# A change to a kernel

A Trainium2 kernel in Tile for eight cores. Each change is traced through the code before it is run; then its result is given, and at the end why.

## The reference

~~~python
import numpy as np
import jax
import jax.numpy as jnp
def _softmax(x, axis=-1):
    return jax.nn.softmax(x, axis=axis)
def _gelu(x):
    return jax.nn.gelu(x, approximate=True)
def _silu(x):
    return jax.nn.silu(x)
def _sigmoid(x):
    return jax.nn.sigmoid(x)
def _layernorm(x, axis=-1, eps=1e-05):
    m = jnp.mean(x, axis=axis, keepdims=True)
    v = jnp.var(x, axis=axis, keepdims=True)
    return (x - m) / jnp.sqrt(v + eps)
def _scatter_add(tgt, idx, src, axis=0):
    return tgt.at[idx].add(src)
def _segment_sum(src, seg, n):
    return jax.ops.segment_sum(src, seg, n)
kernel_name = 'mk_prb_d1_jaxref_r8_0222c1'
def setup_float32(seed: int=0):
    np.random.seed(seed)
    _w = jnp.asarray
    def _L0_attn_setup():
        import jax, jax.numpy as jnp
        import numpy as np
        D_MODEL = 256
        N_HEADS = 16
        HEAD_DIM = D_MODEL // N_HEADS
        NEG_BIG = -1e+30
        key = jax.random.key(0)
        ks = jax.random.split(key, 9)
        B, T = (2, 256)
        s_in = 1.0 / np.sqrt(D_MODEL)
        s_hd = 1.0 / np.sqrt(D_MODEL)
        return {'q_input': jax.random.normal(ks[0], (B, T, D_MODEL), dtype=jnp.float32), 'Wq': jax.random.normal(ks[1], (D_MODEL, D_MODEL), dtype=jnp.float32) * s_in, 'bq': jnp.zeros((D_MODEL,), dtype=jnp.float32), 'Wk': jax.random.normal(ks[2], (HEAD_DIM, D_MODEL), dtype=jnp.float32) * s_in, 'bk': jnp.zeros((HEAD_DIM,), dtype=jnp.float32), 'Wv': jax.random.normal(ks[3], (HEAD_DIM, D_MODEL), dtype=jnp.float32) * s_in, 'bv': jnp.zeros((HEAD_DIM,), dtype=jnp.float32), 'Wo': jax.random.normal(ks[4], (D_MODEL, D_MODEL), dtype=jnp.float32) * s_hd, 'bo': jnp.zeros((D_MODEL,), dtype=jnp.float32)}
    _L0_attn_in = _L0_attn_setup()
    def _L0_ffn_setup():
        import jax, jax.numpy as jnp
        import numpy as np
        H = 256
        M = 176
        E = 32
        TOPK = 6
        G = 8
        TOPK_G = 4
        SH = 2
        B, S = (1, 128)
        key = jax.random.key(0)
        ks = jax.random.split(key, 9)
        sc = 0.02
        return {'x': jax.random.normal(ks[0], (B, S, H), dtype=jnp.float32), 'w_router': jax.random.normal(ks[1], (H, E), dtype=jnp.float32) * sc, 'corr_bias': jax.random.normal(ks[2], (E,), dtype=jnp.float32) * 0.1, 'gate_w': jax.random.normal(ks[3], (E, H, M), dtype=jnp.float32) * sc, 'up_w': jax.random.normal(ks[4], (E, H, M), dtype=jnp.float32) * sc, 'down_w': jax.random.normal(ks[5], (E, M, H), dtype=jnp.float32) * sc, 'sh_gate_w': jax.random.normal(ks[6], (H, M * SH), dtype=jnp.float32) * sc, 'sh_up_w': jax.random.normal(ks[7], (H, M * SH), dtype=jnp.float32) * sc, 'sh_down_w': jax.random.normal(ks[8], (M * SH, H), dtype=jnp.float32) * sc}
    _L0_ffn_in = _L0_ffn_setup()
    _d = {'L0_attn_q_input': _L0_attn_in['q_input'], 'L0_attn_Wq': _L0_attn_in['Wq'], 'L0_attn_bq': _L0_attn_in['bq'], 'L0_attn_Wk': _L0_attn_in['Wk'], 'L0_attn_bk': _L0_attn_in['bk'], 'L0_attn_Wv': _L0_attn_in['Wv'], 'L0_attn_bv': _L0_attn_in['bv'], 'L0_attn_Wo': _L0_attn_in['Wo'], 'L0_attn_bo': _L0_attn_in['bo'], 'L0_ffn_w_router': _L0_ffn_in['w_router'], 'L0_ffn_corr_bias': _L0_ffn_in['corr_bias'], 'L0_ffn_gate_w': _L0_ffn_in['gate_w'], 'L0_ffn_up_w': _L0_ffn_in['up_w'], 'L0_ffn_down_w': _L0_ffn_in['down_w'], 'L0_ffn_sh_gate_w': _L0_ffn_in['sh_gate_w'], 'L0_ffn_sh_up_w': _L0_ffn_in['sh_up_w'], 'L0_ffn_sh_down_w': _L0_ffn_in['sh_down_w']}
    _x0 = _d['L0_attn_q_input']
    _d['L0_attn_q_input'] = jax.random.normal(jax.random.fold_in(jax.random.key(0), 1), (4, 512, 256), dtype=_x0.dtype)
    del _x0
    return _d
def reference_float32(L0_attn_q_input, L0_attn_Wq, L0_attn_bq, L0_attn_Wk, L0_attn_bk, L0_attn_Wv, L0_attn_bv, L0_attn_Wo, L0_attn_bo, L0_ffn_w_router, L0_ffn_corr_bias, L0_ffn_gate_w, L0_ffn_up_w, L0_ffn_down_w, L0_ffn_sh_gate_w, L0_ffn_sh_up_w, L0_ffn_sh_down_w):
    def _L0_attn_ref(q_input, Wq, bq, Wk, bk, Wv, bv, Wo, bo):
        import jax, jax.numpy as jnp
        import numpy as np
        D_MODEL = 256
        N_HEADS = 16
        HEAD_DIM = D_MODEL // N_HEADS
        NEG_BIG = -1e+30
        B, T, _ = q_input.shape
        scale = 1.0 / np.sqrt(HEAD_DIM)
        q = (q_input @ Wq.T + bq).reshape(B, T, N_HEADS, HEAD_DIM).transpose(0, 2, 1, 3)
        k = q_input @ Wk.T + bk
        v = q_input @ Wv.T + bv
        pos = jnp.arange(T)
        mask = pos[None, :] < pos[:, None]
        scores = jnp.einsum('bhtd,bsd->bhts', q, k) * scale
        scores = jnp.where(mask[None, None, :, :], scores, NEG_BIG)
        attn = jax.nn.softmax(scores, axis=-1)
        row_valid = jnp.any(mask, axis=-1)
        attn = attn * row_valid[None, None, :, None].astype(attn.dtype)
        out = jnp.einsum('bhts,bsd->bhtd', attn, v)
        out = out.transpose(0, 2, 1, 3).reshape(B, T, D_MODEL)
        out = out @ Wo.T + bo
        return out
    def _L0_ffn_ref(x, w_router, corr_bias, gate_w, up_w, down_w, sh_gate_w, sh_up_w, sh_down_w):
        import jax, jax.numpy as jnp
        import numpy as np
        H = 256
        M = 176
        E = 32
        TOPK = 6
        G = 8
        TOPK_G = 4
        SH = 2
        B, S = (1, 128)
        b, s, h = x.shape
        xf = x.reshape(-1, h)
        T = xf.shape[0]
        logits = xf @ w_router
        scores = jax.nn.sigmoid(logits)
        sfc = scores + corr_bias
        grp = sfc.reshape(T, G, E // G)
        top2, _ = jax.lax.top_k(grp, 2)
        group_scores = top2.sum(-1)
        _, gidx = jax.lax.top_k(group_scores, TOPK_G)
        group_mask = jax.nn.one_hot(gidx, G, dtype=jnp.float32).sum(axis=1) > 0
        score_mask = jnp.repeat(group_mask, E // G, axis=1)
        masked = jnp.where(score_mask, sfc, -jnp.inf)
        _, topk_idx = jax.lax.top_k(masked, TOPK)
        topk_w = jnp.take_along_axis(scores, topk_idx, axis=1)
        combine = jnp.zeros((T, E), dtype=x.dtype).at[jnp.arange(T)[:, None], topk_idx].add(topk_w)
        g = jnp.einsum('th,ehm->etm', xf, gate_w)
        u = jnp.einsum('th,ehm->etm', xf, up_w)
        eo = jnp.einsum('etm,emh->eth', jax.nn.silu(g) * u, down_w)
        routed = jnp.einsum('te,eth->th', combine, eo)
        shared = jax.nn.silu(xf @ sh_gate_w) * (xf @ sh_up_w) @ sh_down_w
        return (routed + shared).reshape(b, s, h)
    x = L0_attn_q_input
    xn = _layernorm(x, axis=-1)
    x = x + _L0_attn_ref(xn, L0_attn_Wq, L0_attn_bq, L0_attn_Wk, L0_attn_bk, L0_attn_Wv, L0_attn_bv, L0_attn_Wo, L0_attn_bo) + _L0_ffn_ref(xn, L0_ffn_w_router, L0_ffn_corr_bias, L0_ffn_gate_w, L0_ffn_up_w, L0_ffn_down_w, L0_ffn_sh_gate_w, L0_ffn_sh_up_w, L0_ffn_sh_down_w)
    return x
_drawn_inputs = setup_float32
def setup_float32(seed=0):
    import zlib
    import numpy as np
    out = dict(_drawn_inputs(seed))
    spreads = {'L0_attn_bq': (0.0, 0.594),
     'L0_attn_bk': (0.0, 0.8),
     'L0_attn_bv': (0.0, 0.1),
     'L0_attn_bo': (0.0, 0.1)}
    factors = {'L0_ffn_w_router': 4.273,
     'L0_ffn_corr_bias': 3.63,
     'L0_ffn_gate_w': 3.04,
     'L0_ffn_up_w': 3.011,
     'L0_ffn_down_w': 3.015,
     'L0_ffn_sh_gate_w': 2.975,
     'L0_ffn_sh_up_w': 2.924,
     'L0_ffn_sh_down_w': 2.929}
    for name, (base, spread) in spreads.items():
        noise = np.random.default_rng([zlib.crc32(name.encode()), seed]).standard_normal(out[name].shape)
        drawn = base * np.exp(spread * noise) if base else spread * noise
        out[name] = jnp.asarray(drawn.astype(out[name].dtype))
    for name, factor in factors.items():
        out[name] = (out[name] * factor).astype(out[name].dtype)
    return out
def setup_inputs():
    return {k: jnp.asarray(v).astype(jnp.bfloat16) for k, v in setup_float32(0).items()}
def reference(**inputs):
    out = reference_float32(**{k: v.astype(jnp.float32) for k, v in inputs.items()})
    return jax.tree.map(lambda v: v.astype(jnp.bfloat16), out)
~~~

## The kernel

This version passes the check below.

~~~python
import concourse.bass as bass
import concourse.tile as tile
from concourse import mybir
from concourse.masks import make_identity
BF = mybir.dt.bfloat16
F32 = mybir.dt.float32
ALU = mybir.AluOpType
ACT = mybir.ActivationFunctionType
AX = mybir.AxisListType
T = 512
NT = 4
D = 256
E = 32
EL = 16
M = 176
NH = 8
JG = 11
JR = 2 * JG
JT = JR + 2
SAFE2 = 4900.0
ALL8 = [list(range(8))]
PE, DVE, ACTE, POOL, SP = (mybir.EngineType.PE, mybir.EngineType.DVE, mybir.EngineType.Activation, mybir.EngineType.Pool, mybir.EngineType.SP)
def input_shard_spec():
    b = ("core_a", "core_b")
    return {
        "L0_attn_q_input": (b, None, None),
        "L0_attn_Wq": ("hbm", None),
        "L0_attn_bq": ("hbm",),
        "L0_attn_Wo": (None, "hbm"),
        "L0_ffn_gate_w": ("hbm", None, None),
        "L0_ffn_up_w": ("hbm", None, None),
        "L0_ffn_down_w": ("hbm", None, None),
        "L0_ffn_sh_gate_w": (None, "hbm"),
        "L0_ffn_sh_up_w": (None, "hbm"),
        "L0_ffn_sh_down_w": ("hbm", None),
    }
def kernel(tc, ins, outs):
    nc = tc.nc
    out = outs[0]
    x_d = ins["L0_attn_q_input"]
    with (
        tc.sbuf_pool(name="const", bufs=1) as cp,
        tc.sbuf_pool(name="wts", bufs=1) as wp,
        tc.sbuf_pool(name="act", bufs=1) as ap,
        tc.sbuf_pool(name="small", bufs=1) as sp,
        tc.sbuf_pool(name="work", bufs=4) as kp,
        tc.manual_schedule(),
    ):
        x_sb = ap.tile([128, NT, D], BF, name="x_sb")
        xr = x_d[0, :, :].rearrange("(n p) d -> p n d", p=128)
        wq_sb = wp.tile([128, D], BF, name="wq_sb")
        wkv_sb = wp.tile([32, D], BF, name="wkv_sb")
        wr = wp.tile([128, 2, E], BF, name="wr")
        gw = wp.tile([128, 2, EL + 1, M], BF, name="gw")
        uw = wp.tile([128, 2, EL + 1, M], BF, name="uw")
        dw = wp.tile([128, JT, D], BF, name="dw")
        cbias = wp.tile([128, E], BF, name="cbias")
        wo_sb = wp.tile([128, 2, 128], BF, name="wo_sb")
        bo_b = wp.tile([128, D], BF, name="bo_b")
        nc.sync.dma_start(out=x_sb[:, 0:2, :], in_=xr[:, 0:2, :])
        nc.scalar.dma_start(out=x_sb[:, 2:4, :], in_=xr[:, 2:4, :])
        nc.sync.dma_start(out=wq_sb[:], in_=ins["L0_attn_Wq"][:, :])
        nc.scalar.dma_start(out=wkv_sb[0:16, :], in_=ins["L0_attn_Wk"][:, :])
        nc.gpsimd.dma_start(out=wkv_sb[16:32, :], in_=ins["L0_attn_Wv"][:, :])
        nc.scalar.preload_act_table_set("natural_log_exp_and_others")
        nc.sync.dma_start(out=gw[:, :, EL, :], in_=ins["L0_ffn_sh_gate_w"][:, :].rearrange("(p k) m -> p k m", k=2))
        nc.sync.dma_start(out=uw[:, :, EL, :], in_=ins["L0_ffn_sh_up_w"][:, :].rearrange("(p k) m -> p k m", k=2))
        bv_b = wp.tile([128, 17], BF, name="bv_b")
        nc.vector.memset(bv_b[:], 1.0)
        nc.sync.dma_start(out=wr[:], in_=ins["L0_ffn_w_router"][:, :].rearrange("(p k) e -> p k e", k=2))
        nc.sync.dma_start(out=bv_b[:, 0:16], in_=ins["L0_attn_bv"][:].partition_broadcast(128))
        nc.sync.dma_start(out=cbias[:], in_=ins["L0_ffn_corr_bias"][:].partition_broadcast(128))
        for g in range(2):
            for w, nm in ((gw, "L0_ffn_gate_w"), (uw, "L0_ffn_up_w")):
                for k in range(2):
                    nc.sync.dma_start(out=w[:, k, g * 8 : (g + 1) * 8, :],
                                      in_=ins[nm][g * 8 : (g + 1) * 8, :, :].rearrange("e (p k) m -> k p e m", k=2)[k])
        for g in range(2):
            nc.sync.dma_start(out=dw[:, g * JG : (g + 1) * JG, :],
                              in_=ins["L0_ffn_down_w"][g * 8 : (g + 1) * 8, :, :].rearrange("e m h -> (e m) h").rearrange("(p j) h -> p j h", j=JG))
        nc.sync.dma_start(out=dw[:, JR, :], in_=ins["L0_ffn_sh_down_w"][0:128, :])
        nc.sync.dma_start(out=dw[0:48, JR + 1, :], in_=ins["L0_ffn_sh_down_w"][128:176, :])
        wqT = wp.tile([128, 2, 2, 4, 32], BF, name="wqT")
        wkT = wp.tile([128, 2, 4, 32], BF, name="wkT")
        wvT = wp.tile([128, 2, 17], BF, name="wvT")
        bq_r = wp.tile([1, 2, 4, 32], BF, name="bq_r")
        bk_r = wp.tile([1, 4, 32], BF, name="bk_r")
        ones = cp.tile([128, 128], BF, name="ones")
        eps = sp.tile([128, 1], F32, name="eps")
        nc.vector.memset(ones[:], 1.0)
        nc.vector.memset(wqT[:], 0.0)
        nc.vector.memset(bq_r[:], 0.0)
        nc.vector.memset(bk_r[:], 0.0)
        nc.vector.memset(bk_r[:, :, 16:17], 1.0)
        nc.vector.memset(eps[:], 1e-5)
        nc.vector.memset(wkT[:], 0.0)
        nc.vector.memset(wvT[:], 0.0)
        kz = ap.tile([128, 4, T], BF, name="kz")
        nc.vector.memset(kz[:], 0.0)
        ident = cp.tile([128, 128], BF, name="ident")
        make_identity(nc, ident[:])
        nc.gpsimd.dma_start(out=bq_r[:, :, :, 0:16], in_=ins["L0_attn_bq"][:].rearrange("(o s j d) -> o (s j) d", o=1, s=2, j=4))
        nc.gpsimd.dma_start(out=bk_r[:, :, 0:16], in_=ins["L0_attn_bk"][:].unsqueeze(0).unsqueeze(0).broadcast_to([1, 4, 16]))
        hsel = sp.tile([128, 4], BF, name="hsel")
        with nc.allow_low_precision("0 / 1 sums"):
            nc.vector.tensor_reduce(out=hsel[:], in_=ident[:].rearrange("p (j d) -> p j d", d=32), axis=AX.X, op=ALU.add)
        nmask = cp.tile([128, 128], F32, name="nmask")
        nc.gpsimd.memset(nmask[:], 0.0)
        nc.gpsimd.affine_select(out=nmask[:], in_=nmask[:], pattern=[[-1, 128]], base=0, channel_multiplier=1,
                                compare_op=ALU.is_gt, fill=-1e30)
        mpad = ap.tile([128, NT, 4, 32], BF, name="mpad")
        nc.gpsimd.memset(mpad[:], 0.0)
        nc.gpsimd.dma_start(out=wo_sb[:], in_=ins["L0_attn_Wo"][:, :].rearrange("(n p) h -> p n h", p=128))
        nc.gpsimd.dma_start(out=bo_b[:], in_=ins["L0_attn_bo"][:].partition_broadcast(128))
        shw = wp.tile([128, 2, 112], BF, name="shw")
        nc.gpsimd.memset(shw[:, :, 48:64], 0.0)
        nc.gpsimd.tensor_copy(out=shw[:, :, 0:48], in_=gw[:, :, EL, 128:176])
        nc.gpsimd.tensor_copy(out=shw[:, :, 64:112], in_=uw[:, :, EL, 128:176])
        pid = nc.gpsimd.partition_id()
        e_lo = (pid % 2) * EL
        stats = sp.tile([128, NT, 6], F32, name="stats")
        mv = sp.tile([128, NT, 2], F32, name="mv")
        rstd = sp.tile([128, NT], F32, name="rstd")
        xn = ap.tile([128, NT, D], BF, name="xn")
        xnT = ap.tile([128, 2, T], BF, name="xnT")
        xT = ap.tile([128, 2, T], BF, name="xT")
        qT = ap.tile([128, 2, T], BF, name="qT")
        sq = ap.tile([128, 3, T], BF, name="sq")
        v1 = ap.tile([128, NT, 17], BF, name="v1")
        woT = wp.tile([128, D], BF, name="woT")
        bcol = sp.tile([128, 3], F32, name="bcol")
        lgs = sp.tile([128, NT + 1, E], F32, name="lgs")
        flag = sp.tile([128, 1], mybir.dt.int32, name="flag")
        at = ap.tile([128, NT, 128], BF, name="at")
        hT = ap.tile([128, JT, T], BF, name="hT")
        cB = ap.tile([128, 2, T], BF, name="cB")
        mrow = sp.tile([128, NT, 4], F32, name="mrow")
        def square(eng, i, t):
            eng.tensor_tensor(out=sq[:, i, :], in0=t, in1=t, op=ALU.mult)
        with tc.psum_pool(name="ps_p", bufs=1) as pp:
            xn_ps = [pp.tile([128, 2, 2, 128], BF, name=f"xn_ps{m}", tag="ab"[m]) for m in range(2)]
            warm = pp.tile([128, T], F32, name="warm", tag="c")
            xt_ps = [pp.tile([128, 2, 2, 128], BF, name=f"xt_ps{m}", tag="de"[m]) for m in range(2)]
            b_ps = pp.tile([128, 3], F32, name="b_ps", tag="f")
            k_ps = pp.tile([128, T], F32, name="k_ps", tag="g")
            w_ps = pp.tile([128, 2, 256], BF, name="w_ps", tag="h")
            def warmup(n):
                for i in range(n):
                    nc.tensor.matmul(warm[:], lhsT=ones[:], rhs=ones[:].unsqueeze(1).broadcast_to([128, 4, 128]), start=True, stop=True)
            def xt(m):
                for n in (2 * m, 2 * m + 1):
                    for k in range(2):
                        nc.tensor.transpose(xt_ps[m][:, n % 2, k, :], x_sb[:, n, k::2], ident[:])
            def xtcopy(m):
                (nc.vector.tensor_copy if m else nc.scalar.copy)(
                    out=xT[:, :, m * 256 : (m + 1) * 256].rearrange("p k (n t) -> p n k t", n=2), in_=xt_ps[m][:])
            def rs(m):
                r2 = rstd[:, 2 * m : 2 * m + 2]
                nc.scalar.activation(out=r2, in_=mv[:, 2 * m : 2 * m + 2, 1], func=ACT.Ln, bias=eps[:])
                nc.scalar.activation(out=r2, in_=r2, func=ACT.Exp, scale=-0.5)
            def xnorm(m):
                for n in (2 * m, 2 * m + 1):
                    nc.vector.tensor_scalar(out=xn[:, n, :], in0=x_sb[:, n, :], scalar1=mv[:, n, 0:1], scalar2=rstd[:, n : n + 1],
                                            op0=ALU.subtract, op1=ALU.mult)
            def xnt(m):
                for n in (2 * m, 2 * m + 1):
                    for k in range(2):
                        nc.tensor.transpose(xn_ps[m][:, n % 2, k, :], xn[:, n, k::2], ident[:])
                (nc.vector.tensor_copy if m else nc.scalar.copy)(
                    out=xnT[:, :, m * 256 : (m + 1) * 256].rearrange("p k (n t) -> p n k t", n=2), in_=xn_ps[m][:])
            def kcopy(eng, j, lo, hi):
                p = slice(32 * j, 32 * j + 32)
                if eng is nc.scalar:
                    nc.scalar.activation(out=kz[p, j, lo:hi], in_=k_ps[p, lo:hi], func=ACT.Identity, bias=bcol[p, 2:3])
                else:
                    eng.tensor_scalar(out=kz[p, j, lo:hi], in0=k_ps[p, lo:hi], scalar1=bcol[p, 2:3], scalar2=None, op0=ALU.add)
            def qcopy(eng, s, lo, hi, t):
                if eng is nc.scalar:
                    nc.scalar.activation(out=qT[:, s, lo:hi], in_=t, func=ACT.Identity, scale=0.25, bias=bcol[:, s : s + 1])
                else:
                    eng.tensor_scalar(out=qT[:, s, lo:hi], in0=t, scalar1=0.25, scalar2=bcol[:, s : s + 1], op0=ALU.mult, op1=ALU.add)
            def proj(t, w, lo, hi):
                for k in range(2):
                    nc.tensor.matmul(t, lhsT=w[:, k].rearrange("p j d -> p (j d)"), rhs=xnT[:, k, lo:hi], start=(k == 0), stop=(k == 1))
            warmup(5)
            for m in range(2):
                for n in (2 * m, 2 * m + 1):
                    nc.vector.bn_stats(out=stats[:, n, :], in_=x_sb[:, n, :])
                for n in (2 * m, 2 * m + 1):
                    nc.vector.bn_aggr(out=mv[:, n, :], in_=stats[:, n, :])
            xt(0)
            rs(0)
            rs(1)
            xtcopy(0)
            warmup(1)
            for k in range(2):
                nc.tensor.transpose(w_ps[:, k, 0:128], wq_sb[:, k::2], ident[:])
                nc.tensor.transpose(w_ps[:, k, 128:160], wkv_sb[:, k::2], ident[0:32, 0:32])
            xt(1)
            xnorm(0)
            xnorm(1)
            nc.vector.tensor_copy(out=wkT[:, :, :, 0:16], in_=w_ps[:, :, 128:144].unsqueeze(2).broadcast_to([128, 2, 4, 16]))
            nc.vector.tensor_copy(out=wqT[:, :, :, :, 0:16].rearrange("p k s j d -> p k (s j) d"),
                                  in_=w_ps[:, :, 0:128].rearrange("p k (a d) -> p k a d", d=16))
            warmup(1)
            xnt(0)
            nc.scalar.preload_act_table_set("exp_and_others")
            for s in range(2):
                nc.tensor.matmul(b_ps[:, s : s + 1], lhsT=bq_r[:, s, :, :].rearrange("o j d -> o (j d)"), rhs=ones[0:1, 0:1], start=True, stop=True)
            nc.tensor.matmul(b_ps[:, 2:3], lhsT=bk_r[:].rearrange("o j d -> o (j d)"), rhs=ones[0:1, 0:1], start=True, stop=True)
            xnt(1)
            nc.vector.tensor_scalar(out=bcol[:, 0:2], in0=b_ps[:, 0:2], scalar1=0.25, scalar2=None, op0=ALU.mult)
            nc.vector.tensor_copy(out=bcol[:, 2:3], in_=b_ps[:, 2:3])
            q0 = [pp.tile([128, 256], F32, name=f"q0_ps{m}", tag="ca"[m]) for m in range(2)]
            q1 = pp.tile([128, T], F32, name="q1_ps", tag="f")
            proj(k_ps[:, 0:256], wkT, 0, 256)
            proj(q0[0][:], wqT[:, :, 0], 0, 256)
            proj(k_ps[:, 256:T], wkT, 256, T)
            proj(q0[1][:], wqT[:, :, 0], 256, T)
            proj(q1[:], wqT[:, :, 1], 0, T)
            qcopy(nc.vector, 0, 0, 256, q0[0][:])
            kcopy(nc.vector, 0, 0, 128)
            kcopy(nc.vector, 1, 0, 128)
            qcopy(nc.scalar, 0, 256, T, q0[1][:])
            kcopy(nc.scalar, 0, 128, T)
            kcopy(nc.scalar, 1, 128, T)
            qcopy(nc.vector, 1, 0, T, q1[:])
            nc.vector.tensor_copy(out=wvT[:, :, 0:16], in_=w_ps[:, :, 144:160])
            xtcopy(1)
            square(nc.gpsimd, 0, qT[:, 0, :])
            kcopy(nc.vector, 2, 0, T)
            kcopy(nc.vector, 3, 0, T)
        with (
            tc.psum_pool(name="ps_st", bufs=2, reuse_waits="tile") as pst,
            tc.psum_pool(name="ps_f", bufs=3, reuse_waits="tile") as pf,
            tc.psum_pool(name="ps_o", bufs=1, reuse_waits="tile") as po,
        ):
            KB = ((0,), (1, 3), (2,))
            UW = (512, 512, 256)
            qTf = qT[:].rearrange("p s t -> p (s t)")
            def logits():
                t = po.tile([128, T], F32, name="lg_ps", tag="o")
                lg = t[:, 0 : (NT + 1) * E].rearrange("p (n e) -> p n e", e=E)
                v_ps = t[:, 192 : 192 + NT * 17].rearrange("p (n d) -> p n d", d=17)
                for n in range(NT):
                    for k in range(2):
                        nc.tensor.matmul(v_ps[:, n, :], lhsT=xnT[:, k, n * 128 : (n + 1) * 128], rhs=wvT[:, k, :], start=(k == 0), stop=(k == 1))
                for k in range(2):
                    nc.tensor.matmul(lg[:, NT, :], lhsT=ones[:], rhs=wr[:, k, :], start=(k == 0), stop=(k == 1))
                for n in range(NT):
                    for k in range(2):
                        nc.tensor.matmul(lg[:, n, :], lhsT=xT[:, k, n * 128 : (n + 1) * 128], rhs=wr[:, k, :], start=(k == 0), stop=(k == 1))
                nc.vector.tensor_tensor(out=v1[:], in0=v_ps, in1=bv_b[:].unsqueeze(1).broadcast_to([128, NT, 17]), op=ALU.add)
                nc.vector.tensor_copy(out=lgs[:], in_=lg)
                square(nc.vector, 1, qT[:, 1, :])
                square(nc.vector, 2, kz[:, 0, :])
            def scores(u, s, redo):
                pair, i = divmod(u, 3)
                if redo:
                    st = [pf.tile([128, T], F32, name=f"s{hh}_ps", tag="f") for hh in range(2)]
                else:
                    st = [pst.tile([128, 2, T], F32, name="st", tag="st")]
                for hh in range(2):
                    t = st[hh] if redo else st[0][:, hh, :]
                    j = (2 * pair + hh) % 4
                    c = 0
                    for sb in KB[i]:
                        w = T - 128 * sb
                        nc.tensor.matmul(t[:, c : c + w], lhsT=kz[:, j, sb * 128 : (sb + 1) * 128], rhs=qTf[:, bass.ds(s * T + sb * 128, w)],
                                         start=True, stop=True, skip_group_check=True)
                        c += w
                return st
            pu = {}
            def newp(u):
                i = u % 3
                pu[u] = kp.tile([128, 2, UW[i]], BF, name=f"p{i}", tag=f"p{i}", bufs=3)
            def expo(u, st):
                w = UW[u % 3]
                if len(st) == 1:
                    nc.scalar.activation(out=pu[u][:], in_=st[0][:, :, 0:w], func=ACT.Exp)
                    return
                for hh in range(2):
                    nc.scalar.activation(out=pu[u][:, hh, :], in_=st[hh][:, 0:w], func=ACT.Exp)
            def mask(u):
                c = 0
                for sb in KB[u % 3]:
                    d = pu[u][:, :, c : c + 128]
                    nc.gpsimd.affine_select(out=d, in_=d, pattern=[[0, 2], [1, 128]], base=0, channel_multiplier=-1,
                                            compare_op=ALU.is_gt, fill=0.0)
                    c += T - 128 * sb
            def pv(h, o):
                pair, hh = divmod(h, 2)
                for n in range(NT):
                    for sb in range(n + 1):
                        p = pu[3 * pair + (0, 1, 2, 1)[sb]]
                        c = (384 if sb == 3 else 0) + (n - sb) * 128
                        nc.tensor.matmul(o[:, h % 4, n, :], lhsT=p[:, hh, c : c + 128], rhs=v1[:, sb, :], start=(sb == 0), stop=(sb == n))
            def norm(s, o):
                den = kp.tile([128, 4, NT, 1], F32, name="den")
                nc.vector.tensor_scalar(out=den[:], in0=o[:, :, :, 16:17], scalar1=1e-37, scalar2=None, op0=ALU.max)
                nc.vector.reciprocal(out=den[:], in_=den[:])
                nc.vector.tensor_tensor(out=at[:, :, bass.ds(s * 64, 64)].rearrange("p n (h d) -> p h n d", d=16), in0=o[:, :, :, 0:16],
                                        in1=den[:].broadcast_to([128, 4, NT, 16]), op=ALU.mult)
            def row_max(s):
                for n in range(NT):
                    w = (n + 1) * 128
                    nh = min(4, T // w)
                    for j in range(0, 4, nh):
                        t = po.tile([128, T], F32, name="s_ps", tag="o")
                        tv = t[:, 0 : nh * w].rearrange("p (j s) -> p j s", j=nh)
                        nc.tensor.matmul(tv, lhsT=qTf[:, bass.ds(s * T + n * 128, 128)], rhs=kz[:, j : j + nh, 0:w], start=True, stop=True)
                        nc.vector.tensor_tensor(out=tv[:, :, w - 128 : w], in0=tv[:, :, w - 128 : w],
                                                in1=nmask[:].unsqueeze(1).broadcast_to([128, nh, 128]), op=ALU.add)
                        nc.vector.tensor_reduce(out=mrow[:, n, j : j + nh], in_=tv, axis=AX.X, op=ALU.max, negate=True)
                    if n == 0:
                        nc.vector.memset(mrow[0:1, 0, :], 0.0)
                    nc.vector.tensor_copy(out=mpad[:, n, :, 16:17], in_=mrow[:, n, :].unsqueeze(2))
                t = po.tile([128, T], BF, name="mt_ps", tag="o")
                for n in range(NT):
                    nc.tensor.transpose(t[:, n * 128 : (n + 1) * 128], mpad[:, n, :, :].rearrange("p j d -> p (j d)"), ident[:])
                qs = qTf[:, bass.ds(s * T, T)]
                nc.vector.tensor_tensor(out=qs, in0=qs, in1=t[:], op=ALU.add)
            def bound():
                qn = po.tile([128, NT, 3, 4], F32, name="qn_ps", tag="o")
                for n in range(NT):
                    for s in (0, 1):
                        nc.tensor.matmul(qn[:, n, s, :], lhsT=sq[:, s, n * 128 : (n + 1) * 128], rhs=hsel[:], start=True, stop=True)
                    nc.tensor.matmul(qn[:, n, 2, 0:1], lhsT=sq[:, 2, n * 128 : (n + 1) * 128], rhs=ones[:, 0:1], start=True, stop=True)
                yield
                b2 = sp.tile([128, 2], BF, name="b2")
                nc.vector.tensor_reduce(out=b2[:, 0:1], in_=qn[:, :, 0:2, :], axis=AX.XYZ, op=ALU.max)
                nc.vector.tensor_reduce(out=b2[:, 1:2], in_=qn[:, :, 2, 0:1], axis=AX.XY, op=ALU.max)
                yield
                br = po.tile([128, 2, 128], F32, name="br_ps", tag="o")
                for a in range(2):
                    nc.tensor.matmul(br[0:1, a, :], lhsT=b2[:, a : a + 1], rhs=ident[:], start=True, stop=True)
                yield
                b1 = sp.tile([128, 3], F32, name="b1")
                nc.vector.tensor_reduce(out=b1[0:1, 0:2], in_=br[0:1, :, :], axis=AX.X, op=ALU.max)
                nc.vector.tensor_tensor(out=b1[0:1, 2:3], in0=b1[0:1, 0:1], in1=b1[0:1, 1:2], op=ALU.mult)
                nc.vector.tensor_scalar(out=flag[0:1, :], in0=b1[0:1, 2:3], scalar1=SAFE2, scalar2=None, op0=ALU.is_le)
                yield
            r1 = sp.tile([128, NT, E], F32, name="r1")
            msk = sp.tile([128, NT, E], F32, name="msk")
            sc = sp.tile([128, NT, E], F32, name="sc")
            sfc = sp.tile([128, NT, E], F32, name="sfc")
            cmb = sp.tile([128, NT, EL], BF, name="cmb")
            def router():
                nc.gpsimd.tensor_tensor(out=r1[:], in0=lgs[:, NT, :].unsqueeze(1).broadcast_to([128, NT, E]),
                                                in1=mv[:, :, 0:1].broadcast_to([128, NT, E]), op=ALU.mult)
                nc.gpsimd.tensor_tensor(out=r1[:], in0=lgs[:, 0:NT, :], in1=r1[:], op=ALU.subtract)
                nc.gpsimd.tensor_tensor(out=r1[:], in0=r1[:], in1=rstd[:].unsqueeze(2).broadcast_to([128, NT, E]), op=ALU.mult)
                yield
                nc.scalar.activation(out=sc[:], in_=r1[:], func=ACT.Tanh, scale=0.5)
                yield
                nc.gpsimd.tensor_scalar(out=sc[:], in0=sc[:], scalar1=0.5, scalar2=0.5, op0=ALU.mult, op1=ALU.add)
                nc.gpsimd.tensor_tensor(out=sfc[:], in0=sc[:], in1=cbias[:].unsqueeze(1).broadcast_to([128, NT, E]), op=ALU.add)
                yield
                v4 = sfc[:].rearrange("p n (g a b) -> p (n g) a b", a=2, b=2)
                mx = sp.tile([128, NT * 8, 2], F32, name="mx")
                mn = sp.tile([128, NT * 8, 2], F32, name="mn")
                gs = sp.tile([128, NT * 8], F32, name="gs")
                nc.vector.tensor_tensor(out=mx[:], in0=v4[:, :, :, 0], in1=v4[:, :, :, 1], op=ALU.max)
                nc.vector.tensor_tensor(out=mn[:], in0=v4[:, :, :, 0], in1=v4[:, :, :, 1], op=ALU.min)
                nc.vector.tensor_tensor(out=mn[:], in0=mx[:], in1=mn[:], op=ALU.add)
                nc.vector.tensor_tensor(out=gs[:], in0=mx[:, :, 0], in1=mx[:, :, 1], op=ALU.add)
                nc.vector.tensor_tensor(out=mn[:, :, 0], in0=mn[:, :, 0], in1=mn[:, :, 1], op=ALU.max)
                nc.vector.tensor_tensor(out=gs[:], in0=gs[:], in1=mn[:, :, 0], op=ALU.max)
                yield
                t8 = sp.tile([128, NT, 8], F32, name="t8")
                for n in range(NT):
                    nc.vector.max(out=t8[:, n, :], in_=gs[:, n * 8 : (n + 1) * 8])
                pen = sp.tile([128, NT, 8], F32, name="pen")
                gs3 = gs[:].rearrange("p (n g) -> p n g", g=8)
                nc.vector.tensor_tensor(out=pen[:], in0=gs3, in1=t8[:, :, 3:4].broadcast_to([128, NT, 8]), op=ALU.is_lt)
                yield
                nc.vector.scalar_tensor_tensor(
                    out=msk[:].rearrange("p n (g a) -> p (n g) a", a=4),
                    in0=pen[:].rearrange("p n g -> p (n g)").unsqueeze(2).broadcast_to([128, NT * 8, 4]), scalar=-1e30,
                    in1=sfc[:].rearrange("p n (g a) -> p (n g) a", a=4), op0=ALU.mult, op1=ALU.add)
                t8b = sp.tile([128, NT, 8], F32, name="t8b")
                for n in range(NT):
                    nc.vector.max(out=t8b[:, n, :], in_=msk[:, n, :])
                nc.vector.tensor_tensor(out=msk[:], in0=msk[:], in1=t8b[:, :, 5:6].broadcast_to([128, NT, E]), op=ALU.is_ge)
                yield
            def cols(w, jt, k):
                if jt < JR:
                    g, j = divmod(jt, JG)
                    return w[:, k, g * 8 : (g + 1) * 8, :].rearrange("p e m -> p (e m)")[:, j::JG]
                return w[:, k, EL, 0:128]
            def gate_up(jt, wide=False):
                if wide:
                    st = pst.tile([128, 2, T], F32, name="st", tag="st")
                g = st[:, 0, :] if wide else pf.tile([128, T], F32, name="g_ps", tag="f")[:]
                if jt == JT - 1:
                    for k in range(2):
                        nc.tensor.matmul(g[0:112, :], lhsT=shw[:, k, :], rhs=xnT[:, k, :], start=(k == 0), stop=(k == 1))
                    yield
                    yield g[0:48, :], g[64:112, :]
                    return
                for k in range(2):
                    nc.tensor.matmul(g, lhsT=cols(gw, jt, k), rhs=xnT[:, k, :], start=(k == 0), stop=(k == 1))
                yield
                u = st[:, 1, :] if wide else pf.tile([128, T], F32, name="u_ps", tag="f")[:]
                for k in range(2):
                    nc.tensor.matmul(u, lhsT=cols(uw, jt, k), rhs=xnT[:, k, :], start=(k == 0), stop=(k == 1))
                yield g, u
            def early_tanh(jt, g):
                r = 128 if jt < JT - 1 else 48
                e = kp.tile([128, T], F32, name="eg", tag="eg", bufs=2)
                nc.scalar.activation(out=e[0:r, :], in_=g, func=ACT.Tanh, scale=0.5)
                return e[0:r, :]
            def early_mul(jt, e, g, u):
                r = 128 if jt < JT - 1 else 48
                nc.vector.scalar_tensor_tensor(out=e, in0=e, scalar=1.0, in1=g, op0=ALU.add, op1=ALU.mult)
                nc.vector.scalar_tensor_tensor(out=hT[0:r, jt, :], in0=e, scalar=0.5, in1=u, op0=ALU.mult, op1=ALU.mult)
            def attend(units, set_of, fill=None, redo=False):
                o = None
                for u in range(units + 2):
                    if u < units:
                        st = scores(u, set_of(u), redo)
                        newp(u)
                        expo(u, st)
                        mask(u)
                    if fill:
                        fill(u)
                    if u >= 4 and u % 3 == 1:
                        pair = (u - 4) // 3
                        if pair % 2 == 0:
                            o = po.tile([128, 4, NT, 17], F32, name="o_ps", tag="o")
                        for h in (2 * pair, 2 * pair + 1):
                            pv(h, o)
                        if pair % 2:
                            norm(set_of(3 * pair), o)
            gens, rt, bd = {}, router(), bound()
            def gate(jt):
                gens[jt] = gate_up(jt)
                next(gens[jt])
            def up_pe(jt):
                gens[jt] = next(gens[jt])
            def up_post(jt):
                g, u = gens[jt]
                early_mul(jt, early_tanh(jt, g), g, u)
            def up(jt):
                up_pe(jt)
                up_post(jt)
            ahead = {}
            def rows_pe(jt):
                gen = gate_up(jt, wide=jt % 3 != 2)
                next(gen)
                ahead[jt] = next(gen)
            def rows_post(jt):
                g, u = ahead.pop(jt)
                sg = kp.tile([128, T], BF, name="sg")
                nc.scalar.activation(out=sg[:], in_=g, func=ACT.Silu)
                nc.vector.tensor_tensor(out=hT[:, jt, :], in0=u, in1=sg[:], op=ALU.mult)
            STEPS = {
                0: (logits, lambda: next(rt),),
                1: (lambda: gate(JR),),
                2: (lambda: up_pe(JR), lambda: next(bd), lambda: next(bd), lambda: next(rt)),
                3: (lambda: next(bd), lambda: next(bd), lambda: up_post(JR), lambda: gate(JR + 1), lambda: up(JR + 1), lambda: next(rt)),
                5: (lambda: gate(0), lambda: next(rt), lambda: next(rt)),
                6: (lambda: up(0),),
                8: (lambda: gate(1), lambda: next(rt)),
                9: (lambda: up(1),),
                11: (lambda: nc.scalar.preload_act_table_set("silu_and_others"),),
                12: (lambda: rows_pe(2), lambda: rows_pe(3)),
                13: (lambda: rows_post(2),),
            }
            def fill(u):
                for step in STEPS.get(u, ()):
                    step()
            attend(12, lambda u: u // 6, fill)
            rows_pe(4)
            safe = nc.values_load(flag[0:1, 0:1], engines=(PE, DVE, ACTE, POOL, SP), min_val=0, max_val=1)
            with tc.If(safe < 1, preferred_fallthrough_block=False):
                with tc.For_i(0, 2) as s:
                    row_max(s)
                    attend(6, lambda u: s, redo=True)
                nc.scalar.preload_act_table_set("silu_and_others")
            xb = ap.tile([128, NT, D], F32, name="xb")
            cx = sp.tile([128, NT, EL, 16], BF, name="cx")
            nc.gpsimd.tensor_tensor(out=cmb[:], in0=msk[:, :, bass.ds(e_lo, EL)], in1=sc[:, :, bass.ds(e_lo, EL)], op=ALU.mult)
            nc.gpsimd.tensor_copy(out=cx[:], in_=cmb[:].unsqueeze(3).broadcast_to([128, NT, EL, 16]))
            for n in range(NT):
                nc.gpsimd.tensor_tensor(out=xb[:, n, :], in0=x_sb[:, n, :], in1=bo_b[:], op=ALU.add)
            atT = ap.tile([128, NT, 128], BF, name="atT")
            fin = ap.tile([128, NT, 4, D], BF, name="fin")
            out_r = out[:, :, :].rearrange("b (n p) d -> n p b d", p=128)
            def weigh(j0, j1, n):
                ts = slice(n * 128, (n + 1) * 128)
                nc.vector.tensor_tensor(out=hT[:, j0:j1, ts], in0=hT[:, j0:j1, ts],
                                        in1=cB[:, j0 // JG, ts].unsqueeze(1).broadcast_to([128, j1 - j0, 128]), op=ALU.mult)
            WEIGH = {15: (0, 6), 16: (6, JG), 18: (JG, 17), 20: (17, 19), 21: (19, 22)}
            for jt in range(3, JR):
                if jt not in ahead:
                    rows_pe(jt)
                rows_post(jt)
                if jt == 5:
                    t = po.tile([128, D], BF, name="tpo", tag="o")
                    for k in range(2):
                        nc.tensor.transpose(t[:, k * 128 : (k + 1) * 128], wo_sb[:, k, :], ident[:])
                    nc.scalar.copy(out=woT[:], in_=t[:])
                if jt in (9, 10):
                    t = po.tile([128, T], BF, name="cb_ps", tag="o")
                    for n in range(NT):
                        nc.tensor.transpose(t[:, n * 128 : (n + 1) * 128],
                                            cx[:, n, (jt - 9) * 8 : (jt - 8) * 8, :].rearrange("p e r -> p (e r)"), ident[:])
                    nc.scalar.copy(out=cB[:, jt - 9, :], in_=t[:])
                if jt == 6:
                    t = po.tile([128, T], BF, name="at_ps", tag="o")
                    for n in range(NT):
                        nc.tensor.transpose(t[:, n * 128 : (n + 1) * 128], at[:, n, :], ident[:])
                    nc.scalar.copy(out=atT[:].rearrange("p n t -> p (n t)"), in_=t[:])
                if jt in WEIGH:
                    weigh(*WEIGH[jt], 0)
            CH = ((0, 0, D), (1, 0, D), (2, 0, D), (3, 0, 128), (3, 128, 128))
            every = [ap.tile([128, 8, w], BF, name=f"every{i}") for i, (_, _, w) in enumerate(CH)]
            with tc.collective(replica_groups=ALL8, shared_outs=[e[:] for e in every], sems=len(CH)) as cc:
                def finish(i):
                    n, c, w = CH[i]
                    cc.wait_inc(cc.sems[i], 16, acquire=[every[i][:]])
                    ev = every[i][:].rearrange("p (b two) d -> p b two d", two=2)
                    for h, q in enumerate((nc.sync, nc.scalar)):
                        b = slice(2 * h, 2 * h + 2)
                        nc.vector.tensor_tensor(out=fin[:, n, b, c : c + w], in0=ev[:, b, 0, :], in1=ev[:, b, 1, :], op=ALU.add)
                        q.dma_start(out=out_r[n][:, b, c : c + w], in_=fin[:, n, b, c : c + w])
                for i, (n, c, w) in enumerate(CH):
                    ts = slice(n * 128, (n + 1) * 128)
                    cs = slice(c, c + w)
                    y = pf.tile([128, w], F32, name="y_ps", tag="f")
                    nc.tensor.matmul(y[:], lhsT=atT[:, n, :], rhs=woT[:, cs], start=True, stop=False)
                    for m, jt in enumerate((JR, JR + 1, *range(JR))):
                        r = 128 if jt < JT - 1 else 48
                        nc.tensor.matmul(y[:], lhsT=hT[0:r, jt, ts], rhs=dw[0:r, jt, cs], start=False, stop=(m == JT - 1))
                    if i < 2:
                        for m in ((1,), (2, 3))[i]:
                            weigh(0, JG, m)
                            weigh(JG, JR, m)
                    po_sb = ap.tile([128, w], BF, name=f"po_sb{i}")
                    nc.vector.scalar_tensor_tensor(out=po_sb[:], in0=xb[:, n, cs], scalar=0.5, in1=y[:], op0=ALU.mult, op1=ALU.add)
                    cc.remote_dma_broadcast_einops(every[i][:], po_sb[:], remote_sem=cc.sems[i], repeat="R p f -> S p R f")
                    if i:
                        finish(i - 1)
                finish(len(CH) - 1)
~~~

## The check

Each version is built for the chip and then run in the instruction-level simulator with its race detector on. The run must end, and the outputs must be finite and agree with the reference within bounds. A version can fail by a data race, a semaphore race, a deadlock, NaN or inf, wrong values, a read of memory that it has not written, or a refusal by the build. The simulator fills memory that was never written with NaN and refuses most reads of bytes that still belong to an earlier tile. Tile gives a tile its slot at its first write; tiles of one tag take their slots in the order in which the code first writes them, while other ready work may be reordered; a deadlock over slots is found when the kernel is built.

## Change 1, to the kernel above

~~~diff
--- before.py
+++ after.py
@@ -66,7 +66,6 @@
         nc.sync.dma_start(out=gw[:, :, EL, :], in_=ins["L0_ffn_sh_gate_w"][:, :].rearrange("(p k) m -> p k m", k=2))
         nc.sync.dma_start(out=uw[:, :, EL, :], in_=ins["L0_ffn_sh_up_w"][:, :].rearrange("(p k) m -> p k m", k=2))
         bv_b = wp.tile([128, 17], BF, name="bv_b")
-        nc.vector.memset(bv_b[:], 1.0)
         nc.sync.dma_start(out=wr[:], in_=ins["L0_ffn_w_router"][:, :].rearrange("(p k) e -> p k e", k=2))
         nc.sync.dma_start(out=bv_b[:, 0:16], in_=ins["L0_attn_bv"][:].partition_broadcast(128))
         nc.sync.dma_start(out=cbias[:], in_=ins["L0_ffn_corr_bias"][:].partition_broadcast(128))
@@ -92,6 +91,7 @@
         nc.vector.memset(bq_r[:], 0.0)
         nc.vector.memset(bk_r[:], 0.0)
         nc.vector.memset(bk_r[:, :, 16:17], 1.0)
+        nc.vector.memset(bv_b[:, 16:17], 1.0)
         nc.vector.memset(eps[:], 1e-5)
         nc.vector.memset(wkT[:], 0.0)
         nc.vector.memset(wvT[:], 0.0)
@@ -202,6 +202,7 @@
             nc.vector.tensor_copy(out=wkT[:, :, :, 0:16], in_=w_ps[:, :, 128:144].unsqueeze(2).broadcast_to([128, 2, 4, 16]))
             nc.vector.tensor_copy(out=wqT[:, :, :, :, 0:16].rearrange("p k s j d -> p k (s j) d"),
                                   in_=w_ps[:, :, 0:128].rearrange("p k (a d) -> p k a d", d=16))
+            nc.vector.tensor_copy(out=wvT[:, :, 0:16], in_=w_ps[:, :, 144:160])
             warmup(1)
             xnt(0)
             nc.scalar.preload_act_table_set("exp_and_others")
@@ -212,21 +213,17 @@
             nc.vector.tensor_scalar(out=bcol[:, 0:2], in0=b_ps[:, 0:2], scalar1=0.25, scalar2=None, op0=ALU.mult)
             nc.vector.tensor_copy(out=bcol[:, 2:3], in_=b_ps[:, 2:3])
             q0 = [pp.tile([128, 256], F32, name=f"q0_ps{m}", tag="ca"[m]) for m in range(2)]
-            q1 = pp.tile([128, T], F32, name="q1_ps", tag="f")
             proj(k_ps[:, 0:256], wkT, 0, 256)
             proj(q0[0][:], wqT[:, :, 0], 0, 256)
             proj(k_ps[:, 256:T], wkT, 256, T)
             proj(q0[1][:], wqT[:, :, 0], 256, T)
-            proj(q1[:], wqT[:, :, 1], 0, T)
+            xtcopy(1)
             qcopy(nc.vector, 0, 0, 256, q0[0][:])
             kcopy(nc.vector, 0, 0, 128)
             kcopy(nc.vector, 1, 0, 128)
+            kcopy(nc.vector, 1, 128, T)
             qcopy(nc.scalar, 0, 256, T, q0[1][:])
             kcopy(nc.scalar, 0, 128, T)
-            kcopy(nc.scalar, 1, 128, T)
-            qcopy(nc.vector, 1, 0, T, q1[:])
-            nc.vector.tensor_copy(out=wvT[:, :, 0:16], in_=w_ps[:, :, 144:160])
-            xtcopy(1)
             square(nc.gpsimd, 0, qT[:, 0, :])
             kcopy(nc.vector, 2, 0, T)
             kcopy(nc.vector, 3, 0, T)
@@ -238,6 +235,8 @@
             KB = ((0,), (1, 3), (2,))
             UW = (512, 512, 256)
             qTf = qT[:].rearrange("p s t -> p (s t)")
+            q1 = pf.tile([128, T], F32, name="q1_ps", tag="f")
+            proj(q1[:], wqT[:, :, 1], 0, T)
             def logits():
                 t = po.tile([128, T], F32, name="lg_ps", tag="o")
                 lg = t[:, 0 : (NT + 1) * E].rearrange("p (n e) -> p n e", e=E)
@@ -252,6 +251,7 @@
                         nc.tensor.matmul(lg[:, n, :], lhsT=xT[:, k, n * 128 : (n + 1) * 128], rhs=wr[:, k, :], start=(k == 0), stop=(k == 1))
                 nc.vector.tensor_tensor(out=v1[:], in0=v_ps, in1=bv_b[:].unsqueeze(1).broadcast_to([128, NT, 17]), op=ALU.add)
                 nc.vector.tensor_copy(out=lgs[:], in_=lg)
+                qcopy(nc.vector, 1, 0, T, q1[:])
                 square(nc.vector, 1, qT[:, 1, :])
                 square(nc.vector, 2, kz[:, 0, :])
             def scores(u, s, redo):
@@ -321,7 +321,7 @@
                 qs = qTf[:, bass.ds(s * T, T)]
                 nc.vector.tensor_tensor(out=qs, in0=qs, in1=t[:], op=ALU.add)
             def bound():
-                qn = po.tile([128, NT, 3, 4], F32, name="qn_ps", tag="o")
+                qn = pf.tile([128, NT, 3, 4], F32, name="qn_ps", tag="f")
                 for n in range(NT):
                     for s in (0, 1):
                         nc.tensor.matmul(qn[:, n, s, :], lhsT=sq[:, s, n * 128 : (n + 1) * 128], rhs=hsel[:], start=True, stop=True)
@@ -331,7 +331,7 @@
                 nc.vector.tensor_reduce(out=b2[:, 0:1], in_=qn[:, :, 0:2, :], axis=AX.XYZ, op=ALU.max)
                 nc.vector.tensor_reduce(out=b2[:, 1:2], in_=qn[:, :, 2, 0:1], axis=AX.XY, op=ALU.max)
                 yield
-                br = po.tile([128, 2, 128], F32, name="br_ps", tag="o")
+                br = pf.tile([128, 2, 128], F32, name="br_ps", tag="f")
                 for a in range(2):
                     nc.tensor.matmul(br[0:1, a, :], lhsT=b2[:, a : a + 1], rhs=ident[:], start=True, stop=True)
                 yield
@@ -457,9 +457,10 @@
             STEPS = {
                 0: (logits, lambda: next(rt),),
                 1: (lambda: gate(JR),),
-                2: (lambda: up_pe(JR), lambda: next(bd), lambda: next(bd), lambda: next(rt)),
-                3: (lambda: next(bd), lambda: next(bd), lambda: up_post(JR), lambda: gate(JR + 1), lambda: up(JR + 1), lambda: next(rt)),
-                5: (lambda: gate(0), lambda: next(rt), lambda: next(rt)),
+                2: (lambda: up(JR), lambda: next(rt)),
+                3: (lambda: gate(JR + 1), lambda: up(JR + 1), lambda: next(rt)),
+                4: (lambda: next(bd), lambda: next(bd)),
+                5: (lambda: next(bd), lambda: gate(0), lambda: next(bd), lambda: next(rt), lambda: next(rt)),
                 6: (lambda: up(0),),
                 8: (lambda: gate(1), lambda: next(rt)),
                 9: (lambda: up(1),),
~~~

### Trace

1. The hunks, in diff order.
 - (a) The full memset of `bv_b` goes.
 - (b) A memset of `bv_b[:, 16:17]` appears among the other vector memsets.
 - (c) `tensor_copy` into `wvT[:, :, 0:16]` moves up, before `xnt(0)`; it reads `w_ps` (tag h).
 - (d) `q1` leaves pool `pp` tag f. `xtcopy(1)` moves up. `kcopy` of j=1, 128:T goes from scalar to vector. `qcopy` of set 1 leaves this block.
 - (e) `q1` becomes a `pf` tile, tag f (3 slots), and `proj(q1...)` is issued after the pools open.
 - (f) `qcopy(nc.vector, 1, 0, T, q1[:])` enters `logits`, before `square(nc.vector, 1, ...)`.
 - (g) `qn` moves from `po` tag o (1 slot) to `pf` tag f.
 - (h) `br` moves likewise.
 - (i) `STEPS` 2 to 5 are rearranged: `up(JR)` is whole at 2, and `bd` advances at 4, 4, 5, 5.

2. `bv_b` (a, b). Does every column still have a writer? Columns 0 to 15 come from the DMA `out=bv_b[:, 0:16]`, 32 bytes per partition. Column 16 comes from the memset, bytes 32 and 33. The one reader is the `v1` add over all 17 columns, in `logits`, after both in program order, so it has a dependency on each.
 The old memset covered the DMA's bytes and ordered the two; now their bytes are disjoint, 0 to 31 against 32 and 33, and here no order is needed. The Trainium skill's DMA page notes read-modify-write below 512 B. That row concerns line rate and does not say that neighbouring destination bytes are rewritten. The named ranges do not overlap, and a bf16 start at byte 32 is element-aligned on SBUF.

3. `wvT` (c). Could the zero memset erase the copy? `nc.vector.memset(wvT[:], 0.0)` stands well above, on the same engine. The copy follows it and rewrites only columns 0 to 15; column 16 stays 0, so `v_ps` column 16 is 0 and `bv_b` adds 1.0 for the denominator. Its source, `w_ps[:, :, 144:160]`, is written by the `wkv_sb` transposes into 128:160, earlier in the text. Those transposes come before `xt(1)`. The source has its bytes before the read.

4. The tail of the first block (d). `xtcopy(1)` reads `xt_ps[1]`, filled by `xt(1)` before `xnorm(0)`, and writes `xT[:, :, 256:512]`, while `xtcopy(0)` writes 0:256. Its reader is the `lg` matmul in `logits`.
 For `kz`, the pieces are j=0 [0,128) vector and [128,512) scalar; j=1 [0,128) and [128,512) both vector; j=2 and j=3 whole on vector. Every stretch is still covered. Vector's `tensor_scalar` takes one PSUM tensor, `k_ps`, plus the pointer scalar `bcol[p, 2:3]` in SBUF; the page on PSUM allows one PSUM tensor input for VectorE. Input, scalar and output all start at partition 32.
 Scalar and vector reading `k_ps` in one bank is a collision by the PSUM page if both hit one quadrant at once. j=0 is in partitions 0–31, and any same-bank pair of two engines within a tensor is serialized by Tile. `bcol` is written just above both. Covered.

5. The new `q1` (e). Do banks suffice? `pst` takes 2 slots of [2, 512] F32 = 4 KiB each, hence 4 banks; `pf` 3; `po` 1; total 8 of 8, unchanged, since `q1` uses an existing tag of 2 KiB.
 Does the first `pf` write wait for something behind it? Any `pp` tile whose bank it inherits was last read by `xtcopy`, `qcopy`, `kcopy`, the `w_ps` copies or the `bcol` copies. All of these precede it in text and depend only on PE work that also precedes. For example, if it is `xt_ps[1]`'s bank, the release is `xtcopy(1)`, issued before. No cycle arises.
 The operands are `wqT[:, :, 1]` and `xnT` 0:512, both complete by then.

6. `qT` set 1 (f). Who reads `qT[:, 1, :]` before the `qcopy` in `logits`? `scores(0)` is issued before `fill(0)`, but `set_of(0)` is 0, giving columns 0 to 511 of `qTf`. Units 0 to 5 use s=0; unit 6 is the first with s=1, and `logits` runs at `fill(0)`. `square(nc.vector, 1, ...)` directly follows the `qcopy` on vector. The DVE page warns that same-engine read-after-write needs a semaphore; the language generates these for tracked tiles, and both accesses name `qT[:, 1, :]`. The gpsimd `square` reads set 0 in SBUF only. No early reader exists.

7. Slots of tag f in first-write order: 1 `q1`; 2 `g_ps` JR (step 1); 3 `u_ps` JR (2); 4 the 112-row tile of JR+1 (3); 5 `qn` (4); 6 `br` (5); 7 `g_ps` 0 (5); 8 `u_ps` 0 (6); 9 `g_ps` 1 (8); 10 `u_ps` 1 (9); 11 and 12 for `rows_pe(2)` (12).
 Can tile k wait on a read of tile k-3 that comes later? Tile 4 needs `q1` released: `qcopy` at step 0. Tiles 5 and 6 need JR released: `up_post` at step 2, now inside `up`. Tile 7 needs tile 4: read in `up(JR+1)` at step 3. Tile 8 needs `qn`: both `b2` reductions at step 4. Tile 9 needs `br`: the `b1` reduction at the second `next(bd)` of step 5. Tile 10 needs tile 7, read at 6. Tiles 11 and 12 need tiles 8 and 9, read at 6 and 9. Every release is earlier in text, so the ring never closes.

8. Tag o: `lg_ps` at step 0, then `o_ps` at u=4, created after `fill(4)`. Is `lg_ps` released? Its readers `v1` and `lgs` are in step 0. `o_ps` lives from u=4 to `norm` at u=7, and `bound` no longer asks for o, so its steps 4 and 5 cannot meet that live slot.

9. `bound` contents (g, h, i). `qn` is 48 F32 columns; each matmul is a single closed group, so clearing bits does not matter. The reductions read `qn[:, :, 0:2, :]` and `qn[:, :, 2, 0:1]`, exactly the written columns. `br[0:1, ...]` is written and read on partition 0 only. Four advances occur: qn, b2, br, flag; the flag is set at step 5, before `values_load`. `sq` planes 0, 1 and 2 are all written by step 0. The router still advances at 0, 2, 3, 5, 5, 8: six times, with `msk` done at 8. `eg` has two slots, used at steps 2, 3, 6 and 9, each consumed in its own step.

10. Weighing. No fault was found in bytes, slots or order. The riskiest new access is `q1` held in tag f across `scores(0)` and into `logits`; `qcopy` at step 0 releases it before the fourth f tile at step 3, and unit 6 is the first to need its result. The forecast is that the check passes.

Verdict before the run: it passes the check (chance of passing: 93 in 100).

### Result

The version passed the check.

## Why change 1 passed

A near version gave wrong values:

~~~text
AssertionError: relative error 7.953416e-01 > 2e-2
assert 0.7953415870833898 < 0.02
~~~

From that version to this one:

~~~diff
--- before.py
+++ after.py
@@ -92,5 +92,5 @@
         nc.vector.memset(bk_r[:], 0.0)
         nc.vector.memset(bk_r[:, :, 16:17], 1.0)
-        nc.vector.memset(bv_b[:], 1.0)
+        nc.vector.memset(bv_b[:, 16:17], 1.0)
         nc.vector.memset(eps[:], 1e-5)
         nc.vector.memset(wkT[:], 0.0)
~~~

The easiest place to break is the order of two writers of `bv_b`. The DMA `nc.sync.dma_start(out=bv_b[:, 0:16], in_=ins["L0_attn_bv"][:].partition_broadcast(128))` now stands before the vector memset in program order; in the kernel before the change the full memset stood ahead of that DMA. The line `nc.vector.memset(bv_b[:, 16:17], 1.0)` keeps it right: it touches column 16 only, bytes 32 and 33, so the DMA's columns 0 to 15 survive, and all 17 columns have a writer before the `v1` add.

The near version differs in that line alone, as `nc.vector.memset(bv_b[:], 1.0)`. Tile tracks the overlap and orders the memset after the DMA, so there is no race, only a lost value: the value bias becomes 1.0 in every one of its 16 columns. `v1` columns 0 to 15 then carry 1.0 instead of the drawn bias (spread 0.1), while column 16, the denominator, is still 1.0. Everything is finite and ordered, and the check reports `relative error 7.953416e-01 > 2e-2`. The message does not name the tile; the one-line difference does. The rule comes from the code: a later write in program order wins over an overlapping earlier one.

On a chip. No chip run of this version is shown, and a pass in the simulator leaves that open.

The trace in hindsight. The forecast was right. Step 2 decided it: it split `bv_b` into columns 0 to 15 from the DMA and column 16 from the memset.

Step 5 is false in "depend only on PE work": `qcopy` and `kcopy` also read `bcol`, which vector writes; that write precedes them, so no cycle follows. Its list of last readers is also incomplete: `xn_ps[1]`, the only tile of tag b, is last read by the copy in `xnt(1)`, which likewise stands before `proj(q1[:], wqT[:, :, 1], 0, T)` in the text. Step 10 is false in "unit 6 is the first to need its result": `square(nc.vector, 1, qT[:, 1, :])` reads set 1 in `logits`, at step 0, directly after the `qcopy`.

The pass settles, for the build and the simulator, the tag f order of step 7 and the early `q1` slot. No step rested on left-out lines.

To carry over. When a memset is moved past a DMA into the same tile, check that the range it still covers excludes the DMA's columns: tracked ordering prevents the race but lets the later write erase the loaded data.
